# A change to a kernel

A Trainium2 kernel in raw Bass. Each change is traced through the code before it is run; then its result is given, and at the end why.

## The inputs

The reference program's inputs, by name, type and shape:

~~~text
x: float32 [3327, 256]
adj: float32 [3327, 3327]
L0_gnn_W: float32 [256, 256]
L0_gnn_b: float32 [256]
L0_ffn_gate_w: float32 [256, 8]
L0_ffn_gate_b: float32 [8]
L0_ffn_w1: float32 [8, 256, 1024]
L0_ffn_b1: float32 [8, 1024]
L0_ffn_w2: float32 [8, 1024, 256]
L0_ffn_b2: float32 [8, 256]
L1_gnn_W: float32 [256, 256]
L1_gnn_b: float32 [256]
L1_ffn_ln1_g: float32 [256]
L1_ffn_ln1_b: float32 [256]
L1_ffn_ln2_g: float32 [256]
L1_ffn_ln2_b: float32 [256]
L1_ffn_wq: float32 [256, 256]
L1_ffn_bq: float32 [256]
L1_ffn_wk: float32 [256, 256]
L1_ffn_bk: float32 [256]
L1_ffn_wv: float32 [256, 256]
L1_ffn_bv: float32 [256]
L1_ffn_wo: float32 [256, 256]
L1_ffn_bo: float32 [256]
L1_ffn_router_w: float32 [256, 8]
L1_ffn_router_b: float32 [8]
L1_ffn_w1: float32 [8, 256, 1024]
L1_ffn_b1: float32 [8, 1024]
L1_ffn_w2: float32 [8, 1024, 256]
L1_ffn_b2: float32 [8, 256]
~~~

## The kernel

This version passes the check below. Parts that the changes do not touch are left out, as marked.

~~~python
import numpy as np
from contextlib import ExitStack
import concourse.bass as bass
from concourse import mybir
F32 = mybir.dt.float32
F32R = mybir.dt.float32r
BF16 = mybir.dt.bfloat16
I32 = mybir.dt.int32
ALU = mybir.AluOpType
ACT = mybir.ActivationFunctionType
AX = mybir.AxisListType
ds = bass.ds
TOKENS, D, HID, EXPERTS, HEADS = 3327, 256, 1024, 8, 8
P = 128
DK = D // HEADS
NT = -(-TOKENS // P)
NP = NT * P
KT = D // P
HT = HID // P
LAST = TOKENS - (NT - 1) * P
CHUNK = 256
NCH = NP // CHUNK
# ... lines 23 to 25 left out
HG = HEADS // 4
# ... lines 27 to 47 left out
def constants(nc, m, t, s):
# ... lines 49 to 53 left out
    with nc.sbuf_tensor(named("adj_rows"), [P, ROW_RING, NP], F32) as adj_rows, \
# ... lines 55 to 58 left out
        def _(pool):
# ... lines 60 to 70 left out
            c.inc(pool.affine_select(out=m.real[:], in_=m.ones[:, 0:NT], compare_op=ALU.is_gt, fill=0.0,
                                     base=TOKENS, pattern=[[-P, NT]], channel_multiplier=-1))
# ... lines 73 to 121 left out
        def sb(name, shape):
            return self.stack.enter_context(self.nc.sbuf_tensor(named("bn_" + name), shape, F32))
# ... lines 124 to 160 left out
def inverse_roots(nc, m, s):
    guard, rooted = s("guarded"), s("rooted")
    with nc.sbuf_tensor(named("deg_tmp"), [P, 4, NT], F32) as tmp, nc.Block() as block:
# ... lines 164 to 217 left out
def transposed_products(nc, m, s, src, products, take_act, take_dve, n_psum, affine=None, tail_sp=None, on_pool=None):
    turned, copied, multiplied = s("turned"), s("copied"), s("multiplied")
    act_took, dve_took = s("act_took"), s("dve_took")
    with nc.sbuf_tensor(named("xt"), [P, 2, KT, P], F32) as xt, nc.psum_tensor(named("ps_turn"), [P, 2, 512], F32) as ps_turn, \
            nc.psum_tensor(named("ps_prod"), [P, 2, n_psum, 512], F32) as ps, nc.Block() as block:
        @block.tensor
        def _(pe):
            def turn(k):
                if k >= 2:
                    pe.wait_ge(copied, k - 1)
                for j in range(KT):
                    last = pe.transpose(ps_turn[:, k % 2, j * P:(j + 1) * P], src[:, k, j * P:(j + 1) * P], m.ident[:])
# ... lines 230 to 242 left out
        def _(act):
            def copy(k):
# ... lines 245 to 247 left out
                for j in range(KT):
                    if affine:
                        last = act.activation(xt[:, k % 2, j, :], ps_turn[:, k % 2, j * P:(j + 1) * P], ACT.Identity,
                                              bias=affine[1][:, j:j + 1], scale=affine[0][:, j:j + 1])
                if not affine:
                    last = act.activation(xt[:, k % 2].rearrange("p j n -> p (j n)"), ps_turn[:, k % 2, 0:D], ACT.Copy)
# ... lines 254 to 275 left out
RCHUNK = 512
PIECE = 2
PIECES = NT // PIECE
PIECE_RING = 4
RAW_RING = 6
def graph_layer(nc, m, t, s, w, dis, bias, relu, slots, chunks):
    widths = [min(RCHUNK, NP - c * RCHUNK) for c in range(-(-NP // RCHUNK))]
    jobs = [(c, pc) for c in range(len(widths)) for pc in range(PIECES)]
# ... lines 284 to 288 left out
    hi_made, lo_made, used = s("hi_made"), s("lo_made"), s("pieces_used")
    evacuated, multiplied, taken, chain = s("sums_evacuated"), s("rows_multiplied"), s("rows_taken"), s("rows_added")
    zero_made, cleared = s("zero_made"), s("slots_cleared")
    m.pool_dma.append(cleared)
    with ExitStack() as ctx:
        def sb(name, shape, dt=F32):
            return ctx.enter_context(nc.sbuf_tensor(named(name), shape, dt))
# ... lines 296 to 300 left out
        sums, tmp = sb("gnn_sums", [P, 2, KT, RCHUNK]), sb("gnn_tmp", [P, 2, D])
        zeros = sb("zeros", [P, ZERO_COLS])
        acc = ctx.enter_context(nc.psum_tensor(named("ps_acc"), [P, 2, KT, RCHUNK], F32))
        ps = ctx.enter_context(nc.psum_tensor(named("ps_gnn"), [P, RCHUNK // P, 512], F32))
        block = ctx.enter_context(nc.Block())
        @block.gpsimd
        def _(pool):
            pool.memset(zeros[:], 0.0).then_inc(zero_made, 1)
            pool.wait_ge(zero_made, 1)
            cols = chunks * CHUNK // P * D
# ... lines 311 to 346 left out
        def _(pe):
            def rows_times_w(c):
                pe.wait_ge(evacuated, c + 1)
                for i in range(widths[c] // P):
                    if c:
                        pe.wait_ge(taken, first_row_tile[c - 1] + i + 1)
                    for j in range(KT):
                        last = pe.matmul(ps[:, i, 0:D], sums[:, c % 2, j, i * P:(i + 1) * P], w[:, j, :],
                                         start=j == 0, stop=j == KT - 1)
                    last.then_inc(multiplied, 1)
            for g, (c, pc) in enumerate(jobs):
# ... lines 358 to 364 left out
                for a in range(PIECE):
                    k = PIECE * pc + a
                    at = slice(a * n, (a + 1) * n)
                    for j in range(KT):
                        cols = slice(j * P, (j + 1) * P)
# ... lines 370 to 372 left out
                        last = pe.matmul(out, y_lo[:, k, cols], hi[:, g % PIECE_RING, at], start=False, stop=k == NT - 1)
# ... lines 374 to 378 left out
        def _(dve):
# ... lines 380 to 388 left out
            def take(c):
                for i in range(widths[c] // P):
                    k = first_row_tile[c] + i
                    dve.wait_ge(multiplied, k + 1)
                    if k >= 2:
                        dve.wait_ge(chain, k - 1)
                    dve.scalar_tensor_tensor(tmp[:, k % 2, :], ps[:, i, 0:D], dis[:, k:k + 1], bias,
                                             ALU.mult, ALU.add).then_inc(taken, 1)
                    dve.wait_ge(taken, k + 1)
                    if relu:
                        dve.scalar_tensor_tensor(m.x[:, k, :], tmp[:, k % 2, :], 0.0, m.x[:, k, :], ALU.max, ALU.add).then_inc(chain, 1)
                    else:
                        dve.tensor_tensor(m.x[:, k, :], tmp[:, k % 2, :], m.x[:, k, :], ALU.add).then_inc(chain, 1)
# ... lines 402 to 419 left out
def mixture_routes(nc, m, s, bias, top, capacity, chunks, slot_sets, weights, idle_pool=None):
    c_act, c_dve, c_pe = s("route_exp"), s("route_dve"), s("route_sums")
    with ExitStack() as ctx:
        def sb(name, shape, dt=F32):
            return ctx.enter_context(nc.sbuf_tensor(named("rt_" + name), shape, dt))
# ... lines 425 to 428 left out
        steps, full = sb("steps", [P, EXPERTS, NCH]), sb("full", [P, EXPERTS])
        ends, base = sb("ends", [P, EXPERTS + 1]), sb("base", [P, EXPERTS])
# ... lines 431 to 433 left out
        ps = ctx.enter_context(nc.psum_tensor(named("ps_rank"), [P, 2, 512], F32))
# ... lines 435 to 521 left out
        def _(pe):
            for r in range(rounds):
                pe.wait_ge(c_dve, mask_at[r])
                flat = mask[:].rearrange("p t e -> p (t e)")
# ... lines 526 to 537 left out
def expert_layers(nc, m, t, s, layer, chunks, slots, results):
# ... lines 539 to 546 left out
    TT = CHUNK // P
    W = KT * HID
    PAIRS = HT // 2
    with ExitStack() as ctx:
        def sb(name, shape, dt=F32):
            return ctx.enter_context(nc.sbuf_tensor(named("ex_" + name), shape, dt))
        w, w_hi, w_lo = sb("w", [P, 2, 2, W]), sb("w_hi", [P, 2, 2, W], F32R), sb("w_lo", [P, 2, 2, W], F32R)
        b1, b2 = sb("b1", [P, 2, HT]), sb("b2", [P, 2, D])
        rows = sb("rows", [P, 2, TT, D])
# ... lines 556 to 558 left out
        ps_t = ctx.enter_context(nc.psum_tensor(named("ps_ex_t"), [P, KT, 512], F32))
        ps_h = ctx.enter_context(nc.psum_tensor(named("ps_ex_h"), [P, 4, 512], F32))
        ps_o = ctx.enter_context(nc.psum_tensor(named("ps_ex_o"), [P, TT, 512], F32))
# ... lines 562 to 581 left out
        def arrived(eng, n, k):
            eng.wait_ge(loaded[k], n * 24 + (48 - 24 * k))
        @block.tensor
        def _(pe):
            def turn(n, k):
                arrived(pe, n, k)
                for a in range(TT):
                    for j in range(KT):
                        last = pe.transpose(ps_t[:, j, a * P:(a + 1) * P], rows[:, k, a, j * P:(j + 1) * P], m.ident[:])
                last.then_inc(turned, 1)
# ... lines 592 to 596 left out
            def one(n, k, has_next):
                pe.wait_ge(rows_lo, n + 1)
                pe.wait_ge(weights_lo, n * 2 + 5)
                for h in range(HT):
                    pe.wait_ge(gelu_made, n * HT + (h + 1))
                    for j in range(KT):
                        at = slice(j * HID + h * P, j * HID + (h + 1) * P)
                        last = three(ps_h[:, h % 4, 0:CHUNK], w_hi[:, k, 0, at], w_lo[:, k, 0, at],
                                     rt_hi[:, j, :], rt_lo[:, j, :], j == 0, j == KT - 1)
                    last.then_inc(hidden_ps, 1)
                if has_next:
                    turn(n + 1, 1 - k)
                pe.wait_ge(out_made, n + 2)
                pe.wait_ge(hidden_lo, n * PAIRS + 2 * PAIRS)
                pe.wait_ge(weights_lo, n * 2 + 6)
                for a in range(TT):
                    for h in range(HT):
                        at, rows_at = slice(h * D, (h + 1) * D), slice(a * P, (a + 1) * P)
                        last = three(ps_o[:, a, 0:D], hid_hi[:, h, rows_at], hid_lo[:, h, rows_at],
                                     w_hi[:, k, 1, at], w_lo[:, k, 1, at], h == 0, h == HT - 1)
                last.then_inc(out_ps, 1)
            each_chunk(pe, one)
        @block.scalar
        def _(act):
            act.sem_inc(gelu_made, 4)
            def prepare(n, k):
                act.wait_ge(turned, n + 1)
                act.activation(rt_hi[:], ps_t[:, :, 0:CHUNK], ACT.Copy).then_inc(rows_hi, 1)
                arrived(act, n, k)
                for layer in range(2):
                    act.activation(w_hi[:, k, layer, :], w[:, k, layer, :], ACT.Copy).then_inc(weights_hi, 1)
            prepare(0, 0)
            def one(n, k, has_next):
                act.wait_ge(bias_loaded[k], n * 16 + (32 - 16 * k))
                for h in range(HT):
                    act.wait_ge(hidden_ps, n * HT + (h + 1))
                    if h % 2 == 0:
                        act.wait_ge(hidden_lo, n * PAIRS + (h // 2 + 1))
                    act.activation(hid[:, h, :], ps_h[:, h % 4, 0:CHUNK], ACT.Gelu, bias=b1[:, k, h:h + 1]).then_inc(gelu_made, 1)
                if has_next:
                    prepare(n + 1, 1 - k)
            each_chunk(act, one)
        @block.vector
        def _(dve):
            dve.sem_inc(out_ps, 1)
            dve.sem_inc(out_made, 2)
            dve.sem_inc(hidden_lo, PAIRS)
            dve.sem_inc(weights_lo, 4)
            def prepare(n, k):
                dve.wait_ge(rows_hi, n + 1)
                dve.tensor_tensor(rt_lo[:], ps_t[:, :, 0:CHUNK], rt_hi[:].bitcast(F32), ALU.subtract).then_inc(rows_lo, 1)
# ... lines 648 to 652 left out
            def one(n, k, has_next):
                dve.wait_ge(out_ps, n + 1)
                for q in range(PAIRS):
                    two = slice(2 * q, 2 * q + 2)
                    dve.wait_ge(gelu_made, n * HT + (2 * q + 6))
                    dve.tensor_copy(hid_hi[:, two, :], hid[:, two, :]).then_inc(hidden_hi, 1)
                    dve.wait_ge(hidden_hi, n * PAIRS + (q + 1))
                    dve.tensor_tensor(hid_lo[:, two, :], hid[:, two, :], hid_hi[:, two, :].bitcast(F32), ALU.subtract).then_inc(hidden_lo, 1)
                if has_next:
                    prepare(n + 1, 1 - k)
                dve.wait_ge(bias_loaded[k], n * 16 + (32 - 16 * k))
                dve.wait_ge(out_ps, n + 2)
                dve.wait_ge(res_free, n + 1)
                dve.tensor_tensor(res[:, k], ps_o[:, :, 0:D], b2[:, k, :].rearrange("p (a d) -> p a d", a=1).broadcast_to([P, TT, D]),
                                  ALU.add).then_inc(out_made, 1)
            each_chunk(dve, one)
            dve.wait_ge(out_made, chunks + 2)
        @block.gpsimd
        def _(pool):
            pool.sem_inc(res_free, 2)
            with pool.Fori(0, chunks // 2) as i:
                for k in range(2):
                    n = i * 2 + k
                    pool.wait_ge(out_made, n + 3)
                    pool.dma_start(results[ds(i * 2 * CHUNK + k * CHUNK, CHUNK), :].rearrange("(a p) d -> p a d", p=P),
                                   res[:, k]).then_inc(stored[k], 16)
                    pool.wait_ge(stored[k], i * 16 + 16)
                    pool.sem_inc(res_free, 1)
def mixture_gather(nc, m, s, results, gets, weights, x):
    RING = 4
    come = [s(f"row_come{k}") for k in range(RING)]
    added = s("row_added")
    with nc.sbuf_tensor(named("got"), [P, RING, D], F32) as got, nc.Block() as block:
        jobs = [(k, c) for k in range(NT) for c in range(len(gets))]
        @block.gpsimd
        def _(pool):
            for n, (k, c) in enumerate(jobs):
                if n >= RING:
                    pool.wait_ge(added, n - RING + 1)
                pool.indirect_dma_start(out=got[:, n % RING, :], out_offset=None, in_=results,
                                        in_offset=bass.IndirectOffsetOnAxis(gets[c][:, k:k + 1], 0)).then_inc(come[n % RING], 16)
        @block.vector
        def _(dve):
            for n, (k, c) in enumerate(jobs):
                dve.wait_ge(come[n % RING], 16 * (n // RING) + 16)
                if n:
                    dve.wait_ge(added, n)
                dve.scalar_tensor_tensor(x[:, k, :], got[:, n % RING, :], weights[c][:, k:k + 1], x[:, k, :],
                                         ALU.mult, ALU.add).then_inc(added, 1)
            dve.wait_ge(added, len(jobs))
def gate_logits(nc, m, s, src, w):
    def products(pe, xt, ps):
        for j in range(KT):
            last = pe.matmul(ps[:, 0, 0:EXPERTS], xt[:, j, :], w[:, j, :], start=j == 0, stop=j == KT - 1)
        return last
    def take_act(act, k, ps, took):
        act.activation(m.logits[:, k, :], ps[:, 0, 0:EXPERTS], ACT.Copy).then_inc(took, 1)
    def take_dve(dve, k, ps, act_took, took):
        dve.sem_inc(took, 1)
# ... lines 712 to 715 left out
        def sb(name, shape, dt=F32):
            return ctx.enter_context(nc.sbuf_tensor(f"mx{layer}_" + name, shape, dt))
# ... lines 718 to 722 left out
        expert_layers(nc, m, t, s, layer, chunks, slots, results)
        mixture_gather(nc, m, s, results, [get for _, get in slot_sets], weights, x)
def project(nc, m, t, s):
    loaded, kept, bias_added = s("qkv_loaded"), [s("qk_kept0"), s("qk_kept1")], s("bias_added")
    G = 2 * HG
    with nc.sbuf_tensor(named("wqk"), [P, 2, KT, D], F32) as wqk, nc.sbuf_tensor(named("wv"), [P, KT, D], F32) as wv, \
            nc.sbuf_tensor(named("qk_hi"), [P, 2, G, P], F32R) as hi, nc.sbuf_tensor(named("qk_lo"), [P, 2, G, P], F32R) as lo:
        with nc.Block() as block:
            @block.sync
            def _(sp):
                sp.dma_start(wqk[:, 0], t["wq"]).then_inc(loaded, 16)
                sp.dma_start(wqk[:, 1], t["wk"]).then_inc(loaded, 16)
                sp.dma_start(wv[:], t["wv"]).then_inc(loaded, 16)
                sp.wait_ge(loaded, 48)
        def products(pe, xt, ps):
            for g in range(G):
                for j in range(KT):
                    pe.matmul(ps[:, 0, g * P:(g + 1) * P], wqk[:, g // HG, j, g % HG * P:(g % HG + 1) * P], xt[:, j, :],
                              start=j == 0, stop=j == KT - 1)
            for j in range(KT):
                last = pe.matmul(ps[:, 1, 0:D], xt[:, j, :], wv[:, j, :], start=j == 0, stop=j == KT - 1)
            return last
        def take_act(act, k, ps, took):
            if k >= 2:
                act.wait_ge(kept[k % 2], k // 2 * 32)
            for g in range(G):
                last = act.activation(hi[:, k % 2, g, :], ps[:, 0, g * P:(g + 1) * P], ACT.Identity,
                                      bias=m.cols[:, 4 + g:5 + g])
            last.then_inc(took, 1)
        def take_dve(dve, k, ps, act_took, took):
            dve.tensor_tensor(m.xhat[:, k, :], ps[:, 1, 0:D], m.rows[:, 4, :], ALU.add)
            dve.wait_ge(act_took, k + 1)
            for g in range(G):
                last = dve.scalar_tensor_tensor(lo[:, k % 2, g, :], ps[:, 0, g * P:(g + 1) * P], m.cols[:, 4 + g:5 + g],
                                                hi[:, k % 2, g, :].bitcast(F32), ALU.add, ALU.subtract)
            last.then_inc(took, 1)
        def store(sp, act_took, dve_took):
            for k in range(NT):
                sp.wait_ge(act_took, k + 1)
                sp.wait_ge(dve_took, k + 1)
                for n, part in enumerate((hi, lo)):
                    sp.dma_start(m.qk[n, :, :, k * P:(k + 1) * P].rearrange("g p n -> p g n"),
                                 part[:, k % 2].bitcast(F32)).then_inc(kept[k % 2], 16)
            for k in range(2):
                sp.wait_ge(kept[k], 16 * NT)
        def add_output_bias(pool):
            pool.tensor_tensor(m.x[:], m.x[:], m.rows[:, 5:6, :].broadcast_to([P, NT, D]), ALU.add).then_inc(bias_added, 1)
            pool.wait_ge(bias_added, 1)
        transposed_products(nc, m, s, m.xhat, products, take_act, take_dve, 2,
                            affine=(m.cols[:, 0:2], m.cols[:, 2:4]), tail_sp=store, on_pool=add_output_bias)
# ... lines 773 to 1036 stand in the diff
    project(nc, m, t, s)
    attend(nc, m, t, s)
def second_mixture(nc, m, t, s):
    normalise(nc, m, s, m.x, m.xhat)
    scaled, loaded, added = s("ln2_scaled"), s("x_back"), s("back_added")
    with nc.sbuf_tensor(named("x_back"), [P, NT, D], F32) as back, nc.Block() as block:
        @block.sync
        def _(sp):
            sp.dma_start(back[:].rearrange("p t d -> p (t d)"), m.x_kept).then_inc(loaded, 16)
        @block.gpsimd
        def _(pool):
            pool.wait_ge(loaded, 16)
            pool.tensor_tensor(m.x[:], m.x[:], back[:], ALU.add).then_inc(added, 1)
            pool.wait_ge(added, 1)
        @block.vector
        def _(dve):
            dve.tensor_tensor(m.xhat[:], m.xhat[:], m.rows[:, 2:3, :].broadcast_to([P, NT, D]), ALU.mult).then_inc(scaled, 1)
            dve.wait_ge(scaled, 1)
            dve.tensor_tensor(m.xhat[:], m.xhat[:], m.rows[:, 3:4, :].broadcast_to([P, NT, D]), ALU.add).then_inc(scaled, 1)
            dve.wait_ge(scaled, 2)
    mixture(nc, m, t, s, 1, m.xhat, m.router, m.bias8[:, 1, :], CAPACITY, MOE1_CHUNKS, m.slots1, m.results1, m.x)
class Memory:
    def __init__(self, nc, ctx):
        def sb(name, shape, dt=F32):
            return ctx.enter_context(nc.sbuf_tensor("k_" + name, shape, dt))
        def dram(name, shape):
            return nc.dram_tensor(name, shape, F32).ap()
        self.pool_dma = []
        self.x, self.xhat = sb("x", [P, NT, D]), sb("xhat", [P, NT, D])
        self.ident, self.ident_b = sb("ident", [P, P]), sb("ident_b", [P, P], BF16)
        self.ones, self.before = sb("ones", [P, P]), sb("before", [P, P])
        self.real, self.token, self.token_f = sb("real", [P, NT]), sb("token", [P, NT], I32), sb("token_f", [P, NT])
        self.iota, self.falling = sb("iota", [P, 64]), sb("falling", [P, EXPERTS])
        self.multiples = sb("multiples", [P, NCH])
        self.deg, self.dis0, self.dis1 = sb("deg", [P, NT]), sb("dis0", [P, NT]), sb("dis1", [P, NT])
        self.mean, self.rs = sb("mean", [P, NT]), sb("rs", [P, NT])
        self.wg0, self.wg1 = sb("wg0", [P, KT, D]), sb("wg1", [P, KT, D])
        self.gate, self.router = sb("gate", [P, KT, EXPERTS]), sb("router", [P, KT, EXPERTS])
        self.rows, self.cols = sb("rows", [P, N_ROWS, D]), sb("cols", [P, N_COLS])
        self.bias8, self.logits = sb("bias8", [P, 2, EXPERTS]), sb("logits", [P, NT, EXPERTS])
        self.owner = sb("owner", [P, 64], I32)
        self.slots0 = dram("slots0", [MOE0_CHUNKS * CHUNK + TOP_K * NP, D])
        self.slots1 = dram("slots1", [MOE1_CHUNKS * CHUNK + NP, D])
        self.results0, self.results1 = dram("results0", [MOE0_CHUNKS * CHUNK, D]), dram("results1", [MOE1_CHUNKS * CHUNK, D])
        self.x_kept, self.qk = dram("x_kept", [P, NT * D]), dram("qk_parts", [2, 2 * HG, P, NP])
def program(nc, t, out, phases="gnn0 moe0 gnn1 att moe1"):
    NAMES.clear()
    with ExitStack() as ctx:
        used = [0]
        def stage():
            taken = []
            def sem(name):
                used[0] += 1
                taken.append(nc.alloc_semaphore(f"{name}_{used[0]}"))
# ... lines 1091 to 1093 left out
        first, s = stage()
        constants(nc, m, t, s)
        inverse_roots(nc, m, s)
        if "gnn0" in phases:
            graph_layer(nc, m, t, s, m.wg0, m.dis0, m.rows[:, 0, :], False, m.slots0, MOE0_CHUNKS)
        if "moe0" in phases:
            _, s = stage()
            normalise(nc, m, s, m.x, m.xhat)
            mixture(nc, m, t, s, 0, m.xhat, m.gate, m.bias8[:, 0, :], None, MOE0_CHUNKS, m.slots0, m.results0, m.x,
                    idle_pool=lambda: nc.clear_and_free_semaphores([x for x in first if x is not m.pool_dma[0]]))
        if "gnn1" in phases:
            _, s = stage()
            row_stats(nc, m, s)
            graph_layer(nc, m, t, s, m.wg1, m.dis1, m.rows[:, 1, :], True, m.slots1, MOE1_CHUNKS)
# ... lines 1108 to 1113 left out
        _, s = stage()
        put = s("out_stored")
        with nc.Block() as block:
            @block.sync
            def _(sp):
                sp.dma_start(out, m.x[:]).then_inc(put, 16)
                sp.wait_ge(put, 16)
def host_layout(inputs):
    g = {k: np.asarray(v) for k, v in inputs.items()}
    x = np.zeros((NP, D), np.float32)
    x[:TOKENS] = g["x"]
    adj = np.zeros((NP, NP), np.float32)
    adj[:TOKENS, :TOKENS] = g["adj"]
    by_row = adj.T.reshape(PIECES, PIECE, P, NP)
    whole = NP // RCHUNK * RCHUNK
    head = by_row[..., :whole].reshape(PIECES, PIECE, P, whole // RCHUNK, RCHUNK).transpose(3, 0, 2, 1, 4)
    tail = by_row[..., whole:].transpose(0, 2, 1, 3)
    a = {"x": x.reshape(NT, P, D).transpose(1, 0, 2), "adj": adj,
         "adjT": head.reshape(-1, P, PIECE * RCHUNK), "adjT_tail": tail.reshape(PIECES, P, -1)}
# ... lines 1133 to 1138 left out
    rows = ("L0_gnn_b", "L1_gnn_b", "L1_ffn_ln2_g", "L1_ffn_ln2_b", "L1_ffn_bv", "L1_ffn_bo")
    a["rows"] = np.broadcast_to(np.stack([g[n] for n in rows]), (P, N_ROWS, D))
    a["cols"] = np.concatenate([g[n].reshape(KT, P).T for n in ("L1_ffn_ln1_g", "L1_ffn_ln1_b", "L1_ffn_bq", "L1_ffn_bk")], 1)
# ... lines 1142 to 1159 left out
~~~

## The check

Each version is built for the chip and then run in the instruction-level simulator with its race detector on. The run must end, and the outputs must be finite and agree with the reference within bounds. A version can fail by a data race, a semaphore race, a deadlock, NaN or inf, wrong values, a read of memory that it has not written, or a refusal by the build. The simulator fills memory that was never written with NaN and refuses most reads of bytes that still belong to an earlier tile. The race detector takes semaphore waits and drains, with what follows from them, as order. Queue order serves between TensorE's matmuls and transposes, except in the row-tile case below; on another engine it does not order a compute instruction's write after an earlier compute instruction's read, whatever the distance. It also counts as data races, when nothing orders them, two engines on one PSUM bank and 32-partition quadrant, reads included; two matmuls from different row tiles of one tiling mode into one bank and quadrant; and two Pool instructions in which different Q7 cores both read or both write the same 16 partitions, the cores being counted from each operand's start partition. A wait on an engine's compute instruction covers its earlier compute instructions. Most reads of SBUF or PSUM bytes last written under another tensor's name are refused, padding included.

## Change 1, to the kernel above

~~~diff
--- before.py
+++ after.py
@@ -773,264 +773,265 @@
 KEYS = 512
 STACK = 3 * DK
 FOUR = 4
-RING = 4
-POOL_TILES = [k for k in range(NT - 4) if k % 4 != 2]
-def up_to(tiles, k):
-    return sum(x <= k for x in tiles) if k >= 0 else -sum(x > NT + k for x in tiles)
+QT = CHUNK // P
+RING = 6
+POOL_TILES = [i * 23 // 13 for i in range(14)]
+POOL_ADDS = len(POOL_TILES) - 1
+CYCLES = NT // 2
+BLOCKS = HG * NCH
+MAX_AHEAD, ROW_AT, DIVIDE_AT, OUT_AT = 19, 9, 1, 4
+K_PIECES = [(0, 7), (7, 14), (14, 20), (20, NT)]
+def attention_jobs():
+    jobs = {}
+    count = 0
+    full = [("max", qt, hp, kc) for kc in range(NP // KEYS) for qt in range(QT) for hp in range(2)]
+    full += [("tail", 0, hp, NP // KEYS) for hp in range(2)]
+    for cycle in range(-MAX_AHEAD, BLOCKS * CYCLES + OUT_AT + 1):
+        now = []
+        ahead, j = divmod(cycle + MAX_AHEAD, CYCLES)
+        if ahead < BLOCKS:
+            now += [(kind, ahead, qt, hp, kc) for kind, qt, hp, kc in full[2 * j:2 * j + 2]]
+        g, c = divmod(cycle, CYCLES)
+        if c == ROW_AT and 0 <= g + 1 < BLOCKS:
+            now.append(("row", g + 1, 0, 0, 0))
+        if c == OUT_AT and g >= 1:
+            now.append(("out", g - 1, 0, 0, 0))
+        jobs[cycle] = [(count + n,) + job for n, job in enumerate(now)]
+        count += len(now)
+    return jobs
 def attend(nc, m, t, s):
-    KC = -(-NP // KEYS)
-    QT = CHUNK // P
-    N_MAX = QT * FOUR * KC
-    SPREAD = 3
-    MAX_TILES, ROW_TILE = NT - 3, NT - 2
-    DIVIDE_AT, WO_AT = 8, 16
-    ahead = [("max", c) for c in range(N_MAX)] + [("row", half) for half in range(2)]
-    finish = [("out", a) for a in range(QT)]
-    X_BANKS, S_BANKS = 3, 3
-    NH = 2 * NT
-    skipped = [("skip", a) for a in range(QT)]
-    def uses(hg, b, has_next):
-        last = skipped if isinstance(b, int) and b <= 0 else finish
-        order = ahead[:WO_AT] + last + ahead[WO_AT:] if has_next else finish + finish + skipped
-        base = (b + 1) * N_USES + hg * PER_HG
-        return [(kind, c, base + n, n % X_BANKS) for n, (kind, c) in enumerate(order)]
-    N_USES = len(ahead) + len(finish)
-    PER_HG = N_USES * NCH + 3 * QT
-    assert N_USES % X_BANKS == 0 and 3 * QT % X_BANKS == 0
+    jobs = attention_jobs()
+    flat = [job for cycle in sorted(jobs) for job in jobs[cycle]]
+    last_max = {job[2]: job[0] for job in flat if job[1] == "tail"}
+    freed_by_act = [sum(job[1] == "row" for job in flat[:n + 1]) for n in range(len(flat))]
+    UNITS = 2 * NT
+    S_BANKS = 3
     scale = float(DK) ** -0.5
-    k_loaded = [s(f"k_loaded{h}") for h in range(FOUR)]
+    k_loaded = [s(f"k_loaded{p}") for p in range(len(K_PIECES))]
+    keys_loaded, queries_loaded = [s("keys_loaded0"), s("keys_loaded1")], [s("queries_loaded0"), s("queries_loaded1")]
     q_loaded, wo_loaded = [s("q_loaded0"), s("q_loaded1")], s("wo_loaded")
     ones_row = s("ones_row")
     scored, exped, used = s("scored"), s("exped"), s("probs_used")
-    x_made, x_free, max_made, rows_made, context = s("x_made"), s("x_free"), s("max_made"), s("rows_made"), s("context")
-    pool_added, summed = s("pool_added"), s("summed")
+    x_made, x_free, max_made, rows_made = s("x_made"), s("x_free"), s("max_made"), s("rows_made")
+    pool_added, summed, evacuated, context = s("pool_added"), s("summed"), s("evacuated"), s("context")
     with ExitStack() as ctx:
         def sb(name, shape, dt=F32):
             return ctx.enter_context(nc.sbuf_tensor(named("at_" + name), shape, dt))
         def pb(name, shape):
             return ctx.enter_context(nc.psum_tensor("ps_" + name, shape, F32))
         kst, qst = sb("kst", [STACK + 1, FOUR, NP], F32R), sb("qst", [STACK + 1, 2, FOUR, CHUNK], F32R)
+        keys, queries = sb("keys", [P, HG, NP], F32R), sb("queries", [P, 2, CHUNK], F32R)
         probs, wo = sb("probs", [P, RING, FOUR, CHUNK]), sb("wo", [P, HG, D])
         pool_sum = sb("pool_sum", [P, 2, FOUR, CHUNK])
-        part_max, maxima = sb("part_max", [P, QT * FOUR, KC]), sb("maxima", [P, QT * FOUR], BF16)
-        rden, cx = sb("rden", [P, CHUNK]), sb("cx", [P, CHUNK])
-        ps_s, ps_oz = pb("s", [P, S_BANKS, 2, CHUNK]), pb("oz", [P, 2, 2, CHUNK])
-        ps_x = pb("x", [P, X_BANKS, 512])
+        part_max, maxima = sb("part_max", [P, 2, FOUR, QT, NP // KEYS + 1]), sb("maxima", [P, FOUR * QT], BF16)
+        oz, rden, cx = sb("oz", [P, 2, CHUNK]), sb("rden", [P, CHUNK]), sb("cx", [P, CHUNK])
+        ps_s, ps_oz = pb("s", [P, S_BANKS, 2, CHUNK]), pb("oz", [P, 2, CHUNK])
+        ps_x = pb("x", [P, 4, KEYS])
         block = ctx.enter_context(nc.Block())
-        def blocks(eng, one):
-            for hg in range(HG):
-                one(hg, -1, 1, True)
-                one(hg, 0, 0, True)
-                with eng.Fori(0, (NCH - 3) // 2) as i:
-                    one(hg, i * 2 + 1, 1, True)
-                    one(hg, i * 2 + 2, 0, True)
-                one(hg, NCH - 2, 1, True)
-                one(hg, NCH - 1, 0, False)
-        def bank(par, j):
-            return (j + par) % S_BANKS
-        def slot(par, k):
-            return (par * NT + k) % RING
         @block.sync
         def _(sp):
+            def load_stack(hg, piece):
+                cols = slice(K_PIECES[piece][0] * P, K_PIECES[piece][1] * P)
+                for r, part in enumerate((0, 0, 1)):
+                    sp.dma_start(kst[r * DK:(r + 1) * DK, :, cols].bitcast(F32),
+                                 m.qk[part, HG + hg, :, cols].rearrange("(h p) n -> p h n", p=DK)).then_inc(k_loaded[piece], 16)
+            def load_keys(hg):
+                sp.dma_start(keys[:, hg, :].bitcast(F32), m.qk[0, HG + hg]).then_inc(keys_loaded[hg], 16)
+            def load_queries(g):
+                hg, b = divmod(g, NCH)
+                if g >= 2:
+                    sp.wait_ge(x_made, last_max[g - 2] + 1)
+                sp.dma_start(queries[:, g % 2, :].bitcast(F32), m.qk[0, hg, :, b * CHUNK:(b + 1) * CHUNK]).then_inc(queries_loaded[g % 2], 16)
+            def load_query_stack(g):
+                hg, b = divmod(g, NCH)
+                if g >= 2:
+                    sp.wait_ge(scored, (g - 1) * UNITS)
+                for r, part in enumerate((0, 1, 0)):
+                    sp.dma_start(qst[r * DK:(r + 1) * DK, g % 2, :, :].bitcast(F32),
+                                 m.qk[part, hg, :, b * CHUNK:(b + 1) * CHUNK].rearrange("(h p) n -> p h n", p=DK)).then_inc(q_loaded[g % 2], 16)
+            load_queries(0)
+            load_keys(0)
+            load_queries(1)
+            load_query_stack(0)
+            for piece in range(len(K_PIECES)):
+                load_stack(0, piece)
+            load_query_stack(1)
             sp.dma_start(wo[:], t["wo"]).then_inc(wo_loaded, 16)
-            def load_queries(hg, b, par):
-                sp.wait_ge(scored, hg * NCH * NH + 2 * NH if isinstance(b, int) else b * NH + (hg * NCH + 1) * NH)
-                for r, part in enumerate((0, 1, 0)):
-                    sp.dma_start(qst[r * DK:(r + 1) * DK, par, :, :].bitcast(F32),
-                                 m.qk[part, hg, :, ds(b * CHUNK, CHUNK)].rearrange("(h p) n -> p h n", p=DK)).then_inc(q_loaded[par], 16)
-            for hg in range(HG):
-                load_queries(hg, 0, 0)
-                for h in range(FOUR):
-                    for r, part in enumerate((0, 0, 1)):
-                        sp.dma_start(kst[r * DK:(r + 1) * DK, h, :].bitcast(F32),
-                                     m.qk[part, HG + hg, h * DK:(h + 1) * DK, :]).then_inc(k_loaded[h], 16)
-                with sp.Fori(0, NCH // 2) as i:
-                    load_queries(hg, i * 2 + 1, 1)
-                    load_queries(hg, i * 2 + 2, 0)
+            load_keys(1)
+            load_queries(2)
+            for g in range(2, BLOCKS):
+                if g + 1 < BLOCKS and g != NCH + 1:
+                    load_queries(g + 1)
+                load_query_stack(g)
+                if g == NCH:
+                    for piece, (_, end) in enumerate(K_PIECES):
+                        if piece == 2:
+                            load_queries(g + 2)
+                        sp.wait_ge(scored, (NCH - 1) * UNITS + 2 * end)
+                        load_stack(1, piece)
         @block.gpsimd
         def _(pool):
             pool.memset(kst[STACK:STACK + 1].bitcast(F32), 1.0).then_inc(ones_row, 1)
-            pool.sem_inc(pool_added, RING)
-            def one(hg, b, par, has_next):
-                if isinstance(b, int) and b < 0:
-                    return
-                g = b + hg * NCH
+            for g in range(BLOCKS):
                 for n, k in enumerate(POOL_TILES[1:], 1):
-                    pool.wait_ge(exped, g * NH + (2 * k + 2 + S_BANKS))
+                    tile = g * NT + k
+                    pool.wait_ge(exped, 2 * tile + 2)
                     if n == 1:
-                        pool.wait_ge(summed, g + 1)
-                        pool.tensor_tensor(pool_sum[:, par], probs[:, slot(par, POOL_TILES[0])], probs[:, slot(par, k)], ALU.add)\
-                            .then_inc(pool_added, 2)
+                        if g >= 2:
+                            pool.wait_ge(summed, g - 1)
+                        pool.tensor_tensor(pool_sum[:, g % 2], probs[:, (g * NT + POOL_TILES[0]) % RING], probs[:, tile % RING],
+                                           ALU.add).then_inc(pool_added, 1)
                     else:
-                        pool.wait_ge(pool_added, g * len(POOL_TILES) + (n + RING))
-                        pool.tensor_tensor(pool_sum[:, par], pool_sum[:, par], probs[:, slot(par, k)], ALU.add).then_inc(pool_added, 1)
-            blocks(pool, one)
+                        pool.wait_ge(pool_added, g * POOL_ADDS + n - 1)
+                        pool.tensor_tensor(pool_sum[:, g % 2], pool_sum[:, g % 2], probs[:, tile % RING], ALU.add).then_inc(pool_added, 1)
         @block.tensor
         def _(pe):
-            pe.sem_inc(scored, 2 * NH)
-            pe.sem_inc(used, RING)
-            pe.sem_inc(summed, 2)
-            def use_x(hg, b, par, kind, c, u, turn):
-                if kind == "skip":
-                    pe.wait_ge(x_free, u + X_BANKS)
-                    pe.sem_inc(x_made, 1)
-                elif kind == "max":
-                    h, qt, kc = c // (QT * KC), c // KC % QT, c % KC
-                    n = min(KEYS, NP - kc * KEYS)
-                    if isinstance(b, int) and b < 0 and qt == 0 and kc == 0:
-                        pe.wait_ge(k_loaded[h], (hg + 1) * 48)
-                    pe.wait_ge(x_free, u + 1)
-                    pe.matmul(ps_x[:, turn, 0:n], qst[0:STACK, 1 - par, h, qt * P:(qt + 1) * P],
-                              kst[0:STACK, h, kc * KEYS:kc * KEYS + n], start=True, stop=True).then_inc(x_made, 1)
+            def scores(g, k):
+                hg = g // NCH
+                for n, (start, _) in enumerate(K_PIECES):
+                    if k == start and g % NCH == 0:
+                        pe.wait_ge(k_loaded[n], 48 * (hg + 1))
+                for j in range(2):
+                    unit = (g * NT + k) * 2 + j
+                    if unit >= S_BANKS:
+                        pe.wait_ge(exped, unit - S_BANKS + 1)
+                    for hh in range(2):
+                        last = pe.matmul(ps_s[:, unit % S_BANKS, hh, :], kst[:, 2 * j + hh, k * P:(k + 1) * P],
+                                         qst[:, g % 2, 2 * j + hh, :], start=True, stop=True)
+                    last.then_inc(scored, 1)
+            def shares(source, rows, stop):
+                for h in range(FOUR):
+                    last = pe.matmul(ps_oz[h * DK:(h + 1) * DK, 1, :], m.ones[0:rows, 0:DK], source[0:rows, h, :],
+                                     start=False, stop=stop, skip_group_check=True)
+                return last
+            def values(g, k):
+                hg, tile = g // NCH, g * NT + k
+                rows = LAST if k == NT - 1 else P
+                pe.wait_ge(exped, 2 * tile + 2)
+                if k == 0 and g:
+                    pe.wait_ge(evacuated, g)
+                for h in range(FOUR):
+                    last = pe.matmul(ps_oz[h * DK:(h + 1) * DK, 0, :], m.xhat[0:rows, k, (hg * FOUR + h) * DK:(hg * FOUR + h + 1) * DK],
+                                     probs[0:rows, tile % RING, h, :], start=k == 0, stop=k == NT - 1, skip_group_check=True)
+                if k not in POOL_TILES:
+                    last = shares(probs[:, tile % RING], rows, False)
+                last.then_inc(used, 1)
+            def close(g):
+                pe.wait_ge(pool_added, (g + 1) * POOL_ADDS)
+                shares(pool_sum[:, g % 2], P, True).then_inc(summed, 1)
+            def run(job):
+                u, kind, g, qt, hp, kc = job
+                pair = u % 2 * 2
+                if u >= 2 and flat[u - 2][1] == "row":
+                    pe.wait_ge(rows_made, freed_by_act[u - 2])
+                elif u >= 2:
+                    pe.wait_ge(x_free, u - 1 - freed_by_act[u - 2])
+                if kind == "max":
+                    if qt == hp == kc == 0:
+                        pe.wait_ge(queries_loaded[g % 2], g // 2 * 16 + 16)
+                        pe.wait_ge(keys_loaded[g // NCH], 16)
+                    for hh in range(2):
+                        at = slice((2 * hp + hh) * DK, (2 * hp + hh + 1) * DK)
+                        last = pe.matmul(ps_x[:, pair + hh, :], queries[at, g % 2, qt * P:(qt + 1) * P],
+                                         keys[at, g // NCH, kc * KEYS:(kc + 1) * KEYS], start=True, stop=True)
+                elif kind == "tail":
+                    for q in range(QT):
+                        for hh in range(2):
+                            at = slice((2 * hp + hh) * DK, (2 * hp + hh + 1) * DK)
+                            last = pe.matmul(ps_x[:, pair + hh, q * CHUNK:q * CHUNK + NP - kc * KEYS], queries[at, g % 2, q * P:(q + 1) * P],
+                                             keys[at, g // NCH, kc * KEYS:NP], start=True, stop=True)
                 elif kind == "row":
+                    pe.wait_ge(max_made, g + 1)
+                    for h in range(FOUR):
+                        for q in range(QT):
+                            last = pe.matmul(ps_x[STACK:STACK + 1, pair + h // 2, h % 2 * CHUNK + q * P:h % 2 * CHUNK + (q + 1) * P],
+                                             maxima[:, h * QT + q:h * QT + q + 1], m.ident_b[:], start=True, stop=True)
+                else:
+                    pe.wait_ge(context, 2 * (g + 1))
+                    for q in range(QT):
+                        last = pe.matmul(ps_x[:, pair + q, 0:D], cx[:, q * P:(q + 1) * P], wo[:, g // NCH, :], start=True, stop=True)
+                last.then_inc(x_made, 1)
+            pe.wait_ge(ones_row, 1)
+            pe.wait_ge(wo_loaded, 16)
+            for cycle in sorted(jobs):
+                g, c = divmod(cycle, CYCLES)
+                if 0 <= g < BLOCKS:
                     if c == 0:
-                        pe.wait_ge(max_made, b + (hg * NCH + 2))
-                    pe.wait_ge(x_free, u + 1)
-                    for hh in range(2):
-                        for qt in range(QT):
-                            col = (c * 2 + hh) * QT + qt
-                            last = pe.matmul(ps_x[STACK:STACK + 1, turn, hh * CHUNK + qt * P:hh * CHUNK + (qt + 1) * P],
-                                             maxima[:, col:col + 1], m.ident_b[:], start=True, stop=True)
-                    last.then_inc(x_made, 1)
-                else:
-                    if c == 0:
-                        pe.wait_ge(context, (b + hg * NCH) * 2)
-                    pe.wait_ge(x_free, u + 1)
-                    pe.matmul(ps_x[:, turn, 0:D], cx[:, c * P:(c + 1) * P], wo[:, hg, :], start=True, stop=True).then_inc(x_made, 1)
-            def scores(hg, b, par, k, between):
-                g = b + hg * NCH
-                if k == 0:
-                    pe.wait_ge(rows_made, g + 1)
-                for j in (2 * k, 2 * k + 1):
-                    sooner = 0 if par or k else (2 if j == 0 and isinstance(b, int) else 1)
-                    pe.wait_ge(exped, g * NH + (j + 1 + sooner))
-                    for hh in range(2):
-                        h = j % 2 * 2 + hh
-                        last = pe.matmul(ps_s[:, bank(par, j), hh, :], kst[:, h, k * P:(k + 1) * P], qst[:, par, h, :],
-                                         start=True, stop=True)
-                    last.then_inc(scored, 1)
-                    if j % 2 == 0:
-                        between()
-            def sums(par, source, rows, stop):
-                for h in range(FOUR):
-                    last = pe.matmul(ps_oz[h * DK:(h + 1) * DK, par, 1, :], m.ones[0:rows, 0:DK],
-                                     source[0:rows, h, :], start=False, stop=stop, skip_group_check=True)
-                return last
-            direct = [k for k in range(NT) if k not in POOL_TILES]
-            def values(hg, b, par, k):
-                g = b + hg * NCH
-                pe.wait_ge(exped, g * NH + (2 * k + 2 + S_BANKS))
-                rows = LAST if k == NT - 1 else P
-                for h in range(FOUR):
-                    lanes = slice(h * DK, (h + 1) * DK)
-                    last = pe.matmul(ps_oz[lanes, par, 0, :], m.xhat[0:rows, k, (hg * FOUR + h) * DK:(hg * FOUR + h + 1) * DK],
-                                     probs[0:rows, slot(par, k), h, :], start=k == 0, stop=k == NT - 1,
-                                     skip_group_check=True)
-                if k in direct:
-                    last = sums(par, probs[:, slot(par, k)], rows, False)
-                last.then_inc(used, 1)
-            def one(hg, b, par, has_next):
-                first = isinstance(b, int) and b < 0
-                todo = uses(hg, b, has_next)
-                if first and hg == 0:
-                    pe.wait_ge(ones_row, 1)
-                    pe.wait_ge(wo_loaded, 16)
-                if has_next:
-                    if first:
-                        pe.wait_ge(q_loaded[0], 48 * (hg * (NCH // 2 + 1) + 1))
-                    elif par == 0:
-                        pe.wait_ge(q_loaded[1], b * 24 + 48 * (hg * (NCH // 2) + 1))
-                    else:
-                        pe.wait_ge(q_loaded[0], b * 24 + (24 + 48 * (hg * (NCH // 2 + 1) + 1)))
-                if first:
-                    for use in todo:
-                        use_x(hg, b, par, *use)
-                    return
-                g = b + hg * NCH
-                todo, after = (todo, []) if has_next else (todo[:QT], todo[QT:])
-                tail = ahead[N_MAX:] if has_next else []
-                done = [0]
-                def use_up_to(n):
-                    while done[0] < n:
-                        use_x(hg, b, par, *todo[done[0]])
-                        done[0] += 1
-                for k in range(NT):
-                    goal = [min(len(todo) - len(tail), (len(todo) - len(tail)) * (SPREAD * k + j + 1) // (SPREAD * MAX_TILES))
-                            for j in range(SPREAD)]
-                    if k >= ROW_TILE:
-                        goal = [len(todo)] * SPREAD
-                    scores(hg, b, par, k, lambda: use_up_to(goal[0]))
-                    use_up_to(goal[1])
-                    if k:
-                        values(hg, b, par, k - 1)
-                    use_up_to(goal[2])
-                values(hg, b, par, NT - 1)
-                pe.wait_ge(pool_added, g * len(POOL_TILES) + (len(POOL_TILES) + RING))
-                sums(par, pool_sum[:, par], P, True).then_inc(summed, 1)
-                for use in after:
-                    use_x(hg, b + 1, par, *use)
-            blocks(pe, one)
+                        pe.wait_ge(q_loaded[g % 2], g // 2 * 48 + 48)
+                        pe.wait_ge(rows_made, g + 1)
+                    scores(g, 2 * c)
+                    scores(g, 2 * c + 1)
+                for job in jobs[cycle]:
+                    run(job)
+                if g >= 0 and c:
+                    if g < BLOCKS:
+                        values(g, 2 * c - 2)
+                        values(g, 2 * c - 1)
+                elif g >= 1:
+                    values(g - 1, NT - 2)
+                    values(g - 1, NT - 1)
+                    close(g - 1)
         @block.scalar
         def _(act):
-            act.sem_inc(exped, S_BANKS)
-            def one(hg, b, par, has_next):
-                if isinstance(b, int) and b < 0:
-                    if hg:
-                        act.wait_ge(used, hg * NCH * NT + RING)
-                        act.wait_ge(pool_added, hg * NCH * len(POOL_TILES) + RING)
-                    return
-                g = b + hg * NCH
-                for j in range(NH):
-                    k = j // 2
-                    act.wait_ge(scored, g * NH + (j + 1 + 2 * NH))
-                    if j % 2 == 0:
-                        act.wait_ge(used, g * NT + (k + 1))
-                        act.wait_ge(pool_added, g * len(POOL_TILES) + (up_to(POOL_TILES, k - RING) + RING))
-                    act.activation(probs[:, slot(par, k), j % 2 * 2:j % 2 * 2 + 2], ps_s[:, bank(par, j)], ACT.Exp, scale=scale).then_inc(exped, 1)
-            blocks(act, one)
+            def exponentials(g, k):
+                tile = g * NT + k
+                if tile >= RING:
+                    act.wait_ge(used, tile - RING + 1)
+                    before, kb = divmod(tile - RING, NT)
+                    if kb in POOL_TILES:
+                        act.wait_ge(pool_added, before * POOL_ADDS + max(1, POOL_TILES.index(kb)))
+                for j in range(2):
+                    act.wait_ge(scored, 2 * tile + j + 1)
+                    act.activation(probs[:, tile % RING, 2 * j:2 * j + 2], ps_s[:, (2 * tile + j) % S_BANKS], ACT.Exp,
+                                   scale=scale).then_inc(exped, 1)
+            for cycle in sorted(jobs):
+                g, c = divmod(cycle, CYCLES)
+                if 0 <= g < BLOCKS:
+                    exponentials(g, 2 * c)
+                    exponentials(g, 2 * c + 1)
+                for u, kind, block_of, *_ in jobs[cycle]:
+                    if kind == "row":
+                        act.wait_ge(x_made, u + 1)
+                        act.activation(qst[STACK:STACK + 1, block_of % 2, :, :].rearrange("p h n -> p (h n)"),
+                                       ps_x[STACK:STACK + 1, u % 2 * 2:u % 2 * 2 + 2, :].rearrange("p a n -> p (a n)"),
+                                       ACT.Copy, scale=-1.0).then_inc(rows_made, 1)
+                if g >= 1 and c == 0:
+                    act.wait_ge(summed, g)
+                    if g >= 2:
+                        act.wait_ge(context, 2 * (g - 1))
+                    act.activation(oz[:], ps_oz[:], ACT.Copy).then_inc(evacuated, 1)
         @block.vector
         def _(dve):
-            dve.sem_inc(x_free, X_BANKS)
-            def divide(hg, b, par):
-                g = b + hg * NCH
-                dve.wait_ge(summed, g + 3)
-                dve.reciprocal(rden[:], ps_oz[:, par, 1, :]).then_inc(context, 1)
-                dve.wait_ge(context, g * 2 + 1)
-                dve.tensor_tensor(cx[:], ps_oz[:, par, 0, :], rden[:], ALU.mult).then_inc(context, 1)
-            def read_x(hg, b, par, kind, c, u, turn):
+            def take(job):
+                u, kind, g, qt, hp, kc = job
+                pair, heads = slice(u % 2 * 2, u % 2 * 2 + 2), slice(2 * hp, 2 * hp + 2)
                 dve.wait_ge(x_made, u + 1)
-                if kind == "skip":
-                    dve.sem_inc(x_free, 1)
-                elif kind == "max":
-                    kc = c % KC
-                    dve.tensor_reduce(part_max[:, c // KC, kc:kc + 1], ps_x[:, turn, 0:min(KEYS, TOKENS - kc * KEYS)],
-                                      AX.X, ALU.max).then_inc(x_free, 1)
-                    if c == N_MAX - 1:
-                        dve.wait_ge(x_free, u + 1 + X_BANKS)
-                        dve.tensor_reduce(maxima[:], part_max[:], AX.X, ALU.max).then_inc(max_made, 1)
-                elif kind == "row":
-                    dve.tensor_scalar(qst[STACK:STACK + 1, 1 - par, c * 2:c * 2 + 2, :].rearrange("p h n -> p (h n)"),
-                                      ps_x[STACK:STACK + 1, turn, :], -1.0, None, ALU.mult).then_inc(x_free, 1)
-                    if c == 1:
-                        dve.wait_ge(x_free, u + 1 + X_BANKS)
-                        dve.sem_inc(rows_made, 1)
+                if kind == "max":
+                    if qt == hp == kc == 0 and g >= 2:
+                        dve.wait_ge(max_made, g - 1)
+                    dve.tensor_reduce(part_max[:, g % 2, heads, qt, kc], ps_x[:, pair, :], AX.X, ALU.max).then_inc(x_free, 1)
+                elif kind == "tail":
+                    both = ps_x[:, pair, :].rearrange("p a (q n) -> p a q n", q=QT)
+                    dve.tensor_reduce(part_max[:, g % 2, heads, :, kc], both[:, :, :, 0:TOKENS - kc * KEYS], AX.X, ALU.max).then_inc(x_free, 1)
+                    if hp == 1:
+                        dve.wait_ge(x_free, u + 1 - freed_by_act[u])
+                        dve.tensor_reduce(maxima[:], part_max[:, g % 2].rearrange("p h q k -> p (h q) k"), AX.X, ALU.max).then_inc(max_made, 1)
                 else:
-                    xs = m.x[:, ds(b * QT + (c - QT), 1), :].rearrange("p a d -> p (a d)")
-                    dve.tensor_tensor(xs, ps_x[:, turn, 0:D], xs, ALU.add).then_inc(x_free, 1)
-            def one(hg, b, par, has_next):
-                first = isinstance(b, int) and b < 0
-                todo = uses(hg, b, has_next)
-                todo, after = (todo, []) if has_next else (todo[:QT], todo[QT:])
-                for n, use in enumerate(todo):
-                    if n == (DIVIDE_AT if has_next else 0) and not first and not (isinstance(b, int) and b == 0):
-                        divide(hg, b - 1, 1 - par)
-                    read_x(hg, b, par, *use)
-                if not has_next:
-                    divide(hg, b, par)
-                    for use in after:
-                        read_x(hg, b + 1, par, *use)
-            blocks(dve, one)
-            dve.wait_ge(x_free, HG * PER_HG + X_BANKS)
+                    b = g % NCH * QT
+                    dve.tensor_tensor(m.x[:, b:b + QT, :], ps_x[:, pair, 0:D], m.x[:, b:b + QT, :], ALU.add).then_inc(x_free, 1)
+            for cycle in sorted(jobs):
+                g, c = divmod(cycle, CYCLES)
+                for job in jobs[cycle]:
+                    if job[1] != "row":
+                        take(job)
+                if g >= 1 and c == DIVIDE_AT:
+                    dve.wait_ge(evacuated, g)
+                    if g >= 2:
+                        dve.wait_ge(context, 2 * g - 2)
+                    dve.reciprocal(rden[:], oz[:, 1, :]).then_inc(context, 1)
+                    dve.wait_ge(context, 2 * g - 1)
+                    dve.tensor_tensor(cx[:], oz[:, 0, :], rden[:], ALU.mult).then_inc(context, 1)
+            dve.wait_ge(x_free, len(flat) - freed_by_act[-1])
 def attention(nc, m, t, s):
     normalise(nc, m, s, m.x, m.x, keep=m.x_kept)
     normalise(nc, m, s, m.x, m.xhat)
~~~

### Trace

1. Hunks in order.
 - Constants: RING 4 to 6, a new POOL_TILES, K_PIECES, and the static schedule `attention_jobs`.
 - Counters: `flat`, `last_max`, `freed_by_act`.
 - Semaphores: keys_loaded, queries_loaded and evacuated are new; k_loaded is now per piece.
 - Buffers: keys, queries and oz are new, probs grows, part_max is reshaped, ps_oz is single, ps_x has four banks.
 - Sync: new loads in new order.
 - Pool: sums over `tile % RING`.
 - PE: per-cycle scores, jobs, values, close.
 - ACT: exponentials, the row copy (formerly on DVE), the oz evacuation.
 - DVE: paired reductions, divide from oz, x update.

2. Numbers. NT=26, NP=3328, LAST=127, NCH=13, HG=2, BLOCKS=26, CYCLES=13, UNITS=52. POOL_TILES is 0,1,3,5,7,8,10,12,14,15,17,19,21,23, so POOL_ADDS=13. `full` has 6*2*2=24 max jobs and 2 tails, 26 in all, which `full[2 * j:2 * j + 2]` covers over 13 cycles. Block a's maxima run from cycle 13a-19 to 13a-7, its row at 13a-4, its scores from 13a, its out at 13a+17. The range ends at 342, which holds block 25's out. No job is dropped.

3. Space. attend holds about 53248+8192+26624+2048+24576+2048+8192+448+16+2048+1024+1024 = 129488 bytes per partition. The Memory class adds about 67.8 kB. The sum is near 197 kB against about 208 KiB (212992), so roughly 15 kB is spare. PSUM: 3 banks for ps_s, 1 for ps_oz, 4 for ps_x, exactly 8.

4. Row tiles in the max jobs. Does `queries[at, ...]` with K=32 put two row tiles in one bank? hh=0 goes to bank `pair`, hh=1 to `pair + hh`. In the tail, q=0 and q=1 of one hh share a bank but also one row tile. Job u+2 reuses the bank, perhaps from another row tile, after `pe.wait_ge(x_free, u - 1 - freed_by_act[u - 2])`, and DVE's read follows x_made. Starts 0/32/64/96 are legal tile positions by the Trainium skill's TensorE page. The count is right: u-1 jobs run through u-2, less the rows among them. If u-2 is a row, rows_made is awaited instead. No two row tiles meet.

5. Row job. bf16 maxima columns times ident_b write partition 96, columns `h % 2 * CHUNK + q * P` in bank `pair + h // 2`; all 1024 columns are written before ACT reads them. The flattened order equals (h n). ACT starts at partition 96 on both sides. Can ACT overwrite a qst row still in use? Block g+1's row shares its slot with g-1, and ACT has by then waited on `scored` values of block g, which cover block g-1. `scores` waits `rows_made` at g+1.

6. maxima and part_max. A new block's first job waits `max_made, g - 1`, covering the reduce of block g-2 on that slot. The final reduce waits x_free at u+1 less rows, its own count. Is maxima overwritten while PE reads it for the previous row? DVE skips rows, but it waits x_made for jobs numbered above that row, and PE's later increments cover it. Padded key 3327 stays out through `0:TOKENS - kc * KEYS`, which is 255. Shapes agree: [P,2,512] to [P,2], and [P,2,2,255] to [P,2,2].

7. Using only the hi parts for the maxima changes the shift slightly. The shift enters numerator and denominator alike, so the quotient stays.

8. ps_oz in one bank. `start=k == 0` for each head clears the bits of its own quadrant. Tile 0 is a pool tile, so the first shares come at k=2, find bits clear in columns 256 to 511 and overwrite; later ones add, and close adds pool_sum. This is the PSUM page's idiom of first_mm on only the first matmul in that bank and quadrant. Tile 25 is direct with 127 rows, so the padded key never enters. Before block g's k=0, PE waits `evacuated, g`; ACT copies after `summed, g`. The two engines never meet in the bank.

9. oz, rden, cx. ACT's evacuation for g>=2 waits context 2(g-1), which the multiply of block g-2 raised. The reciprocal waits 2g-2, the multiply 2g-1. Does the cx write for block g-1 at cycle (g,1) race the out of block g-2? That out ran at (g-1,4), and DVE waited for its x_made in `take`. Closed there.

10. Probs ring. exp of tile t waits `used` at t-5, meaning tile t-6 is finished by PE. If tile t-6 is a pool tile, it also waits for add number max(1, index). Example: g=1, k=1: tile 27 reuses tile 21, index 12, wait 12; add 12 is the one reading tile 21. First add: index 0 is read with index 1, and max(1,0) covers it. pool_sum slot g%2 waits `summed, g - 1`, the close of g-2.

11. Deadlock at a block edge. In cycle (g,0) PE runs scores 0 and 1, jobs, values 24 and 25, close. Unit 3 of the block needs its unit 0 exponentiated, and ACT has nothing blocking that. ACT then waits summed g; close needs Pool's 13 adds, whose last reads tile 23. In cycle (g,1) scores 2 and 3 reach unit 7, which needs unit 4: ACT runs it after evacuation, and close is already issued. PE waits evacuated next. DVE's divide comes after its cycle's jobs. No cycle forms.

12. Sync queue. queries(2) waits last_max[0], met at cycle -7, and it follows all first loads and wo, so PE's `wo_loaded` wait is met. At g=13: queries 14, then query stack 13 (scored 624), then pieces at 624+14 and 624+28, queries 15 (last_max[13], cycle 6 of block 12), then the rest. Tiles below `end` of block 12 are scored before each overwrite. g=14 skips queries 15, already loaded. Block 15's maxima start at cycle 7 of block 13, so the order holds. Each semaphore's next round is issued after a wait that follows PE's earlier wait: k_loaded 48 then 96, q_loaded in 48s, queries_loaded in 16s.

13. m.x rows of block 0 are updated again by block 13 on DVE. The first update raises x_free, PE waits on that, and DVE waits on later x_made. The final wait is `len(flat) - freed_by_act[-1]`, all DVE jobs.

14. Negative cycles: divmod(-19,13) is (-2,7); PE's `g >= 0 and c` and `g >= 1` guards skip values and close. At g=26, c=0 PE closes block 25, ACT evacuates, and DVE divides at c=1.

15. Weighing. No fault was found. The riskiest access is the row-tiled write of ps_x by max jobs, closed by the bank choice `pair + hh` with the x_free wait; next is the single ps_oz bank, closed by `pe.wait_ge(evacuated, g)`. Remaining doubt lies in builder rules for 32-row float32r matmuls, on which the Trainium skill does not say. The forecast is a pass.

Verdict before the run: it passes the check (chance of passing: 84 in 100).

### Result

The version passed the check. It also gave the right result on a Trainium2 chip.

## Why change 1 passed

A near version read memory that it had not written, or went out of bounds:

~~~text
RuntimeError: Attempt to read data for sbuf tensor at_maxima_104 (id: 129) accessed memory that's potentially conflicting with
  - zeros_76 (line 295, 
~~~

From that version to this one (the hunks that bear on the fault; 3 others are left out):

~~~diff
--- before.py
+++ after.py
@@ -791,7 +791,7 @@
         ahead, j = divmod(cycle + MAX_AHEAD, CYCLES)
         if ahead < BLOCKS:
-            now += [(kind, ahead) + rest for kind, *rest in (tuple(f) for f in full[2 * j:2 * j + 2]) for rest in [tuple(rest)]]
+            now += [(kind, ahead, qt, hp, kc) for kind, qt, hp, kc in full[2 * j:2 * j + 2]]
         g, c = divmod(cycle, CYCLES)
-        if c == ROW_AT and g + 1 < BLOCKS:
+        if c == ROW_AT and 0 <= g + 1 < BLOCKS:
             now.append(("row", g + 1, 0, 0, 0))
         if c == OUT_AT and g >= 1:
~~~

The place most easily broken is the prologue of `attention_jobs`, where cycles run from -19. The line `if c == ROW_AT and 0 <= g + 1 < BLOCKS:` keeps it right.

The near version lacked `0 <=`. At cycle -17, `divmod(-17, 13)` is (-2, 9), so it appended a row job for block -1. PE's `pe.wait_ge(max_made, g + 1)` is then a wait for 0, which holds at once. The row matmuls read `maxima`, whose first write, the reduce after block 0's second tail, belongs to cycle -7. The message names exactly that tensor, read where `zeros` of the graph layer had left its bytes; it gives no instruction, but the row matmuls are the only reads of `maxima` in the printed code. The rule, that most reads of bytes last written under another tensor's name are refused, comes from the stated check, and the message shows it for this read.

With the guard the first row is block 0's at cycle -4, and its wait for `max_made` 1 covers the reduce. The stray row would also have raised `rows_made` one early, loosening every later `pe.wait_ge(rows_made, g + 1)`; not run.

Three other hunks differ too; they are not printed here. The other printed line, `now += ...`, builds the same tuples in both versions.

The trace in hindsight. The forecast was right, but the near version's risk was not examined. Step 2's "its row at 13a-4" takes one row per block without testing negative blocks, and step 14 looks at negative cycles only through the guards on values and close; `0 <= g + 1` is not quoted. Steps 4, 6, 8, 9 and 10 close the real races with sound counts. One slip, in step 5: "`scores` waits `rows_made` at g+1"; that wait stands in PE's cycle loop before `scores(g, 2 * c)`, with the same effect. The recounted sums, 129488 bytes and the load order of step 12 among them, hold. The result settles step 15's doubt on 32-row float32r matmuls: the build accepts them, and the chip gave the right result.

To carry over. When a static schedule starts at negative cycles, evaluate each job's condition there: a job for block -1 turns a wait on `g + 1` into a wait for 0, so its operands may not yet be written.
